# A change to a kernel

A Trainium2 kernel in Tile. Each change is traced through the code before it is run; then its result is given, and at the end why.

## The inputs

From the reference program:

~~~python
kernel_name = 'mk_gnn_ffn_d1_gnn_r8_b6500b'
def setup_inputs(seed: int=0):
    np.random.seed(seed)
    _w = jnp.asarray
    def _rec_inputs():
        import jax
        import jax.numpy as jnp
        _gk = jax.random.key(seed)
        x = -0.0002928 + 1 * jax.random.normal(jax.random.fold_in(_gk, 1), (2048, 256), jnp.float32)
        _s = jax.random.randint(jax.random.fold_in(_gk, 2), (32768,), 0, 2048, jnp.int32)
        _d = jax.random.randint(jax.random.fold_in(_gk, 3), (32768,), 0, 2048, jnp.int32)
        _loop = jnp.arange(2048, dtype=jnp.int32)
        src = jnp.concatenate([_s, _d, _loop])
        dst = jnp.concatenate([_d, _s, _loop])
        _o = jnp.argsort(dst, stable=True)
        src = src[_o]
        dst = dst[_o]
        edge_weight = 0.000469736 + 0.999927 * jax.random.normal(jax.random.fold_in(_gk, 12), (67584,), jnp.float32)
        node_vec1 = jax.random.uniform(jax.random.fold_in(_gk, 13), (2048, 1), jnp.float32, 0.0, 1)
        return (x, src, dst, edge_weight, node_vec1)
    x, src, dst, edge_weight, node_vec1 = _rec_inputs()
    def _L0_gnn_setup():
        import jax, jax.numpy as jnp
        import numpy as np
        IN_FEATURES = 2048
        OUT_FEATURES = 2048
        NNZ = 125000
        BATCH = 256
        key = jax.random.key(seed)
        k1, k2, k3 = jax.random.split(key, 3)
        x = jax.random.normal(k1, (IN_FEATURES, BATCH), dtype=jnp.float32)
        values = jax.random.normal(k2, (NNZ,), dtype=jnp.float32)
        indices = jax.random.randint(k3, (2, NNZ), 0, OUT_FEATURES, dtype=jnp.int64)
        bias = jnp.zeros((OUT_FEATURES, 1), dtype=jnp.float32)
        return {'x': x, 'values': values, 'indices': indices, 'bias': bias}
    _L0_gnn_all = _L0_gnn_setup()
    _L0_gnn_in = {k: v for k, v in _L0_gnn_all.items() if k in ()}
    del _L0_gnn_all
    def _L0_ffn_setup():
        import jax, jax.numpy as jnp
        import numpy as np
        TOP_K = 2
        LN_EPS = 1e-05
        key = jax.random.key(seed)
        ks = jax.random.split(key, 8)
        B, S, D, E, H = (16, 1024, 256, 8, 1024)
        x = jax.random.normal(ks[0], (B, S, D), dtype=jnp.float32)
        Wr = jax.random.normal(ks[1], (D, E), dtype=jnp.float32) * 0.1
        br = jnp.zeros((E,), dtype=jnp.float32)
        ln_g = jnp.ones((E, D), dtype=jnp.float32)
        ln_b = jnp.zeros((E, D), dtype=jnp.float32)
        W1 = jax.random.normal(ks[2], (E, D, H), dtype=jnp.float32) * (1.0 / np.sqrt(D))
        b1 = jnp.zeros((E, H), dtype=jnp.float32)
        W2 = jax.random.normal(ks[3], (E, H, D), dtype=jnp.float32) * (1.0 / np.sqrt(H))
        b2 = jnp.zeros((E, D), dtype=jnp.float32)
        return {'x': x, 'Wr': Wr, 'br': br, 'ln_g': ln_g, 'ln_b': ln_b, 'W1': W1, 'b1': b1, 'W2': W2, 'b2': b2}
    _L0_ffn_all = _L0_ffn_setup()
    _L0_ffn_in = {k: v for k, v in _L0_ffn_all.items() if k in ('Wr', 'br', 'ln_g', 'ln_b', 'W1', 'b1', 'W2', 'b2')}
    del _L0_ffn_all
    return {'x': x, 'src': src, 'dst': dst, 'edge_weight': edge_weight, 'node_vec1': node_vec1, 'L0_ffn_Wr': _L0_ffn_in['Wr'], 'L0_ffn_br': _L0_ffn_in['br'], 'L0_ffn_ln_g': _L0_ffn_in['ln_g'], 'L0_ffn_ln_b': _L0_ffn_in['ln_b'], 'L0_ffn_W1': _L0_ffn_in['W1'], 'L0_ffn_b1': _L0_ffn_in['b1'], 'L0_ffn_W2': _L0_ffn_in['W2'], 'L0_ffn_b2': _L0_ffn_in['b2']}
~~~

## The kernel

This version passes the check below. Parts that the changes do not touch are left out, as marked.

~~~python
# ... lines 1 to 4 stand in the diff
from concourse._compat import with_exitstack
from concourse.bass import ds
from concourse.masks import make_identity
F32 = mybir.dt.float32
BF16 = mybir.dt.bfloat16
F16 = mybir.dt.float16
I32 = mybir.dt.int32
AF = mybir.ActivationFunctionType
OP = mybir.AluOpType
AX = mybir.AxisListType
PSUM = bass.MemoryType.PSUM
DRAM = bass.MemoryType.DRAM
WAITS = mybir.DependencyInfo(mybir.DependencyClass.Sync, mybir.DependencyReason.DATA)
P = 128
EPS = 1e-5
@with_exitstack
def kernel_body(
    ctx: ExitStack,
    tc: tile.TileContext,
    x: bass.AP,
    src: bass.AP,
    dst: bass.AP,
    edge_weight: bass.AP,
    node_vec1: bass.AP,
    Wr: bass.AP,
    br: bass.AP,
    ln_g: bass.AP,
    ln_b: bass.AP,
    W1: bass.AP,
    b1: bass.AP,
    W2: bass.AP,
    b2: bass.AP,
    out: bass.AP,
):
    nc = tc.nc
    N, D = x.shape
    NE, _, H = W1.shape
    E = src.shape[0]
    NB = N // P
    EJ = E // P
    KD = D // P
    KH = H // P
    GC = 2
    NG = N // GC
    GQ = NG // P
    RK = NB * GC
# ... lines 51 to 57 stand in the diff
    NF = (2 * N // P + NE - 1) // TT
    NU = NF + NE
    DX = D + NE
    RW = D + 4
    AHEAD = 2
    EARLY = 3
    consts = ctx.enter_context(tc.tile_pool(name="consts", bufs=1))
    small = ctx.enter_context(tc.tile_pool(name="small", bufs=2))
# ... lines 66 to 106 stand in the diff
    nc.gpsimd.iota(tok1, pattern=[[P, NB], [0, 4]], base=1, channel_multiplier=1,
                   allow_small_or_imprecise_dtypes=True)
    spare_r = consts.tile([P, TT], F32, name="spare_r")
    nc.gpsimd.iota(spare_r, pattern=[[P, TT]], base=N, channel_multiplier=1,
                   allow_small_or_imprecise_dtypes=True)
    seen = consts.tile([P, NE], F32, name="seen")
    nc.gpsimd.iota(seen, pattern=[[NB, NE]], base=0, channel_multiplier=0,
                   allow_small_or_imprecise_dtypes=True)
    lists = consts.tile([P, P], F32, name="lists")
    slot_e = consts.tile([P, NU], F32, name="slot_e")
    tile_0 = consts.tile([P, TT, NU], F32, name="tile_0")
    slot_i = consts.tile([1, NU + 2], I32, name="slot_i")
    xr_d = dram.tile([N + TS, RW], F32, name="xr_d")
    y_d = dram.tile([N + TS, D], F32, name="y_d")
    cols_d = dram.tile([NE, P, KH + 2 * KD], F32, name="cols_d")
# ... lines 122 to 163 stand in the diff
                                op1=OP.add)
    def get_run(q):
        runs[q] = find.tile([P, EJ], I32, name="run", bufs=3)
        nc.gpsimd.indirect_dma_start(
            out=runs[q],
            out_offset=None,
            in_=dst.rearrange("(p j) -> p j", p=P),
# ... lines 171 to 179 stand in the diff
        nc.vector.tensor_scalar(at_i[:, q:q + 1], a, float(E - P), None, op0=OP.min)
        wins[q] = []
        for name, t, dt in (("s", src, I32), ("d", dst, I32), ("w", edge_weight, F32)):
            w = find.tile([P, P], dt, name=f"win_{name}", bufs=3)
            nc.gpsimd.indirect_dma_start(
                out=w,
                out_offset=None,
                in_=one_d(t),
                in_offset=bass.IndirectOffsetOnAxis(ap=at_i[:, q:q + 1], axis=0),
            )
            wins[q].append(w)
    def block_stats(bn, mv, t, blocks):
        for b in blocks:
            nc.vector.bn_stats(bn[:, b, :], t[:, b, :D])
            nc.vector.bn_aggr(mv[:, b, :], bn[:, b, :])
    prep = pool("prep", 2)
# ... lines 196 to 202 stand in the diff
    pair = lambda n: iota_b[:, None, :n].rearrange("p o (n t) -> p o n t", t=2) \
# ... lines 204 to 245 stand in the diff
        hr = hotr.tile([P, GH, 3, RK], BF16, name="hr")
        w = w2[:, g * GH:(g + 1) * GH].rearrange("p g i t -> p (g i) t")
        nc.vector.tensor_tensor(
# ... lines 249 to 411 stand in the diff
                                  none[:, None, :D].to_broadcast([P, TT, D]))
            if n == NH - 3:
# ... lines 414 to 424 stand in the diff
        used_i, min_val=0, max_val=E,
# ... lines 426 to 432 stand in the diff
        for b in range(NB):
            nc.vector.tensor_scalar(acc[:, b, :D], acc[:, b, :D], nv_c[:, b:b + 1], None,
# ... lines 435 to 442 stand in the diff
        ) as ps_any:
            off = anyp.tile([P, NB], F32, name="off", bufs=1)
            nc.gpsimd.iota(off, pattern=[[-P, NB]], base=0, channel_multiplier=0,
                           allow_small_or_imprecise_dtypes=True)
            with tc.For_i(0, E // P, 1) as t:
                cells = []
                for name, a, dt in (("s_t", src, I32), ("d_t", dst, I32),
                                    ("w_t", edge_weight, F32)):
                    cell = anyp.tile([P, 1], dt, name=name)
                    nc.sync.dma_start(cell, by_tile(a)[ds(t, 1)].rearrange("t p o -> (t p) o"))
                    cells.append(cell)
                s_t, d_t, w_t = cells
                g = anyp.tile([P, DX], F32, name="g")
                nc.gpsimd.indirect_dma_start(
                    out=g,
                    out_offset=None,
                    in_=xn_d[:, :],
                    in_offset=bass.IndirectOffsetOnAxis(ap=d_t, axis=0),
                )
                s_f = anyp.tile([P, 1], F32, name="s_f")
                nc.vector.tensor_copy(s_f, s_t)
                s_b = anyp.tile([P, NB], F32, name="s_b")
                nc.vector.tensor_scalar(s_b, off, s_f, None, op0=OP.add)
                for b in range(NB):
                    hot = anyp.tile([P, P], F32, name="hot")
                    nc.vector.tensor_scalar(hot, iota_p, s_b[:, b:b + 1], w_t, op0=OP.is_equal,
                                            op1=OP.mult)
                    ps = ps_any.tile([P, DX], F32, name="ps")
                    nc.tensor.matmul(ps, hot, g, start=True, stop=True)
                    nc.vector.tensor_add(acc[:, b, :], acc[:, b, :], ps)
    right = lambda name, bufs, **k: ctx.enter_context(
        tc.tile_pool(name=name, bufs=bufs, side="right", reuse_waits="tile", **k))
    NA = 10
    wpool = right("wpool", 1)
    slotp = right("slot", 2)
    ps_x = ctx.enter_context(tc.tile_pool(name="ps_x", bufs=1, side="right", space=PSUM))
    ps_r = ctx.enter_context(tc.tile_pool(name="ps_r", bufs=1, side="right", space=PSUM))
    route_s = ctx.enter_context(ExitStack())
    route = route_s.enter_context(
        tc.tile_pool(name="route", bufs=2, side="right", reuse_waits="tile"))
    def new_set(pool, i, n=TT):
        return (
            pool.tile([P, n, RW], F32, name=f"xs{i}"),
            pool.tile([P, KD, H], F32, name=f"w1_{i}"),
            pool.tile([P, KH, D], F32, name=f"w2_{i}"),
            pool.tile([P, KH + 2 * KD], F32, name=f"ec{i}"),
            pool.tile([P, D], F32, name=f"b2_{i}"),
        )
    def new_head(pool, i, n=TT):
        return (
            pool.tile([P, KD, n * P], F32, name=f"xeT{i}"),
            pool.tile([P, n], F32, name=f"wt{i}"),
            pool.tile([P, n, D], F32, name=f"b2w{i}"),
        )
    class Slot:
        def __init__(self, i, n, set_, to, head_, early=False):
            self.i, self.n, self.set, self.to, self.head, self.early = i, n, set_, to, head_, early
    sets = [new_set(wpool, i) for i in range(AHEAD + 1)]
    tos = [wpool.tile([P, TT], I32, name=f"to_i{i}") for i in range(AHEAD + 6)]
# ... lines 502 to 504 left out
    for i in range(EARLY + NF):
        k = i - EARLY if i - EARLY < LAST else i - EARLY + 1
        if k < NF:
            whole.append(Slot(k if i >= EARLY else i, TT, i % len(sets), i % (AHEAD + 2), i % 2,
# ... lines 509 to 512 left out
    with tc.manual_schedule(engines=ALL - {ET.Pool}):
# ... lines 514 to 516 left out
        squares = route.tile([P, NB], F32, name="squares", bufs=1)
        def square(b):
            sq = route.tile([P, D], F32, name="sq")
            nc.scalar.activation(sq, acc[:, b, :D], AF.Square, bias=less_m[:, b:b + 1], scale=1.0,
                                 accum_out=squares[:, b:b + 1])
        def batch(i, b, n):
            return {"i": i, "b": b, "n": n, "full": [P, n, NE]}
        def wide(s, t):
            return t[:, :, None].to_broadcast(s["full"])
        def roots(s):
            s["sd"] = sd2 = route.tile([P, 2, s["n"]], F32, name=f"sd2{s['i']}", bufs=1)
            sq = squares[:, s["b"]:s["b"] + s["n"]]
            nc.scalar.activation(sd2[:, 0, :], sq, AF.Sqrt, bias=eps_sb, scale=1.0 / D)
            nc.scalar.activation(sd2[:, 1, :], sq, AF.Sqrt, bias=eps2_sb, scale=(1.0 + EPS) / D)
        def scales(s):
            b0 = s["b"]
            s["r"] = r = route.tile([P, 2, s["n"]], F32, name=f"r{s['i']}", bufs=1)
            nc.vector.reciprocal(r, s["sd"])
            ms = route.tile([P, s["n"]], F32, name=f"ms{s['i']}", bufs=1)
            nc.vector.tensor_mul(ms, less_m[:, b0:b0 + s["n"]], r[:, 1, :])
            s["rec"] = rec = route.tile([P, s["n"], RW], F32, name=f"rec{s['i']}", bufs=1)
            for j in range(s["n"]):
                nc.scalar.activation(rec[:, j, :D], acc[:, b0 + j, :D], AF.Identity,
                                     bias=ms[:, j:j + 1], scale=r[:, 1, j:j + 1])
            nc.sync.dma_start(y_d[:N, :].rearrange("(b p) d -> p b d", p=P)[:, b0:b0 + s["n"], :],
                              acc[:, b0:b0 + s["n"], :D])
        def logits(s):
            s["z"] = z = route.tile(s["full"], F32, name=f"z{s['i']}", bufs=1)
            nc.vector.tensor_mul(z, acc[:, s["b"]:s["b"] + s["n"], D:], wide(s, s["r"][:, 0, :]))
            nc.vector.tensor_add(z, z, br_sb[:, None, :].to_broadcast(s["full"]))
            s["top"] = route.tile([P, 2, s["n"]], F32, name=f"top{s['i']}", bufs=1)
            s["hit"] = route.tile([P, s["n"], 2, NE], F32, name=f"hit{s['i']}", bufs=1)
        def best(s, i):
            top, hit, rec, z = s["top"], s["hit"], s["rec"], s["z"]
            io = iota_p[:, None, :NE].to_broadcast(s["full"])
            nc.vector.tensor_reduce(top[:, i, :], z, AX.X, OP.max)
            other = route.tile(s["full"], F32, name=f"other{s['i']}", bufs=1)
            nc.vector.tensor_tensor(other, z, wide(s, top[:, i, :]), OP.is_lt)
            nc.vector.scalar_tensor_tensor(other, other, float(NE), io, op0=OP.mult, op1=OP.add)
            nc.vector.tensor_reduce(rec[:, :, D + i], other, AX.X, OP.min)
            nc.vector.tensor_tensor(hit[:, :, i, :], io,
                                    rec[:, :, D + i:D + i + 1].to_broadcast(s["full"]), OP.is_equal)
            if i == 0:
                nc.vector.scalar_tensor_tensor(z, hit[:, :, 0, :], -3.0e38, z, op0=OP.mult,
                                               op1=OP.add)
        def count(s):
# ... lines 563 to 569 left out
            nc.vector.tensor_reduce(more, sel.rearrange("p b e -> p e b"), AX.X, OP.add)
# ... lines 571 to 573 left out
        def sum_counts(s):
# ... lines 575 to 577 left out
            nc.tensor.matmul(pc, ones_b, seen_b[:, None, :].to_broadcast(s["full"]), start=False,
# ... lines 579 to 589 left out
        def set_shares(s):
            e, rec = s["odds"], s["rec"]
            both = route.tile([P, s["n"]], F32, name=f"both{s['i']}", bufs=1)
            nc.vector.tensor_scalar(both, e, 1.0, None, op0=OP.add)
            nc.vector.reciprocal(rec[:, :, D + 2], both)
# ... lines 595 to 640 left out
        def choose_rows(s):
            pt = ps_x.tile([P, KD, TS], F32, name="px")
# ... lines 643 to 713 left out
        nc.gpsimd.iota(tile_0[:, :, :NF], pattern=[[1, TT], [TT, NF]], base=0,
                       channel_multiplier=0, allow_small_or_imprecise_dtypes=True)
        nc.gpsimd.iota(tile_0[:, :, NF:], pattern=[[1, TT], [1, NE]], base=0,
                       channel_multiplier=0, allow_small_or_imprecise_dtypes=True)
        over = route.tile([P, NE], F32, name="over", bufs=1)
        nc.gpsimd.iota(over, pattern=[[-N, NE]], base=P - 1, channel_multiplier=0,
                       allow_small_or_imprecise_dtypes=True)
        enough = route.tile([P, NE], F32, name="enough", bufs=1)
        nc.gpsimd.iota(enough, pattern=[[N, NE]], base=TS, channel_multiplier=0,
                       allow_small_or_imprecise_dtypes=True)
# ... lines 724 to 726 left out
        nc.gpsimd.iota(place1, pattern=[[1, TS]], base=1, channel_multiplier=0,
                       allow_small_or_imprecise_dtypes=True)
        chosen = route.tile([P, NA, TS], F32, name="chosen", bufs=1)
        def get_weights(s, e1, e2, e3, e4):
            xs, w1, w2, ec, b2r = sets[s.set]
# ... lines 732 to 745 left out
        def load_slot(s):
            e = ds(offs[s.i], 1)
            tk = slotp.tile([P, TT], F32, name="tk")
            for t in range(s.n):
                pick = slotp.tile([P, P], F32, name="pick", bufs=1)
                nc.vector.scalar_tensor_tensor(pick, iota_p, tile_0[:, t, s.i:s.i + 1], lists,
                                               op0=OP.is_equal, op1=OP.mult,
                                               accum_out=tk[:, t:t + 1])
            to = slotp.tile([P, TT], F32, name="to")
# ... lines 755 to 760 left out
        def head(s):
            xs = sets[s.set][0]
            pt = ps_x.tile([P, KD, TS], F32, name="px")
# ... lines 764 to 776 left out
        def set_weights(s):
            xs, w1, w2, ec, b2r = sets[s.set]
# ... lines 779 to 787 left out
        def layer_1(s, between={}):
            xs, w1, w2, ec, b2r = sets[s.set]
            xeT = heads[s.head][0]
            hT = slotp.tile([P, KH, TS], F32, name="hT")
            for c in range(KH):
# ... lines 793 to 798 left out
                nc.scalar.activation(hT[:, c, :s.n * P], ph, AF.Gelu, bias=ec[:, c:c + 1],
                                     scale=1.0)
# ... lines 801 to 807 left out
                py = ps_y.tile([P, D], F32, name="py")
# ... lines 809 to 877 left out
        pt = choose_rows(first_b)
# ... lines 879 to 898 left out
        _, offs = nc.values_load_multi_w_load_instructions(
            slot_i[0:1, :NU], engines=[mybir.EngineType.SP], min_val=0, max_val=NE - 1,
            skip_runtime_bounds_check_because="a count of at most NE - 1 ends",
        )
# ... lines 903 to 907 left out
        more_w = ctx.enter_context(tc.tile_pool(name="more_w", bufs=1, reuse_waits="tile"))
# ... lines 909 to 916 left out
    _, (n_whole, n_half) = nc.values_load_multi_w_load_instructions(
        slot_i[0:1, NU:NU + 2], min_val=0, max_val=NF,
        skip_runtime_bounds_check_because="the sums of the experts' slots",
    )
    at = lambda ss, i: ss[i] if i < len(ss) else None
# ... lines 922 to 943 left out
def kernel(**inputs):
# ... lines 945 to 949 left out
    for name in _INS:
        a = np.ascontiguousarray(inputs[name])
        arrays[f"in_{name}"] = a
        args.append(nc.dram_tensor(f"in_{name}", a.shape, mybir.dt.from_np(a.dtype),
                                   kind="ExternalInput").ap())
    args.append(nc.dram_tensor("out_0", (2048, 256), F32, kind="ExternalOutput").ap())
# ... lines 956 to 959 left out
~~~

## The check

Each version is built for the chip and then run in the instruction-level simulator with its race detector on. The run must end, and the outputs must be finite and agree with the reference within bounds. A version can fail by a data race, a semaphore race, a deadlock, NaN or inf, wrong values, a read of memory that it has not written, or a refusal by the build. The simulator fills memory that was never written with NaN and refuses most reads of bytes that still belong to an earlier tile. Tile gives a tile its slot at its first write; tiles of one tag take their slots in the order in which the code first writes them, while other ready work may be reordered; a deadlock over slots is found when the kernel is built. The race detector takes semaphore waits and drains, with what follows from them, as order. Queue order serves between TensorE's matmuls and transposes, except in the row-tile case below; on another engine it does not order a compute instruction's write after an earlier compute instruction's read, whatever the distance. It also counts as data races, when nothing orders them, two engines on one PSUM bank and 32-partition quadrant, reads included; two matmuls from different row tiles of one tiling mode into one bank and quadrant; and two Pool instructions in which different Q7 cores both read or both write the same 16 partitions, the cores being counted from each operand's start partition. A wait on an engine's compute instruction covers its earlier compute instructions. Most reads of SBUF or PSUM bytes last written under another tensor's name are refused, padding included.

## Change 1, to the kernel above

~~~diff
--- before.py
+++ after.py
@@ -1,4 +1,5 @@
 from contextlib import ExitStack
+from functools import partial
 import concourse.bass as bass
 import concourse.tile as tile
 from concourse import mybir
@@ -51,7 +52,13 @@
     GB = P // GC
     GH = GB // 2
     QP = P // RK
-    CB = 4
+    STEP = E // NG
+    BACK = 4 * STEP
+    RUN_0 = 2 * BACK + P
+    GROUPS = (2, 3, 3, 4, 4)
+    CB0 = 7
+    QUOTA = 4
+    LAG = 5
     TS = 256
     TT = TS // P
     SURE = (2 * N // P - NE) // TT
@@ -66,41 +73,78 @@
     dram = ctx.enter_context(tc.tile_pool(name="dram", bufs=1, space=DRAM))
     gnn = ctx.enter_context(ExitStack())
     xpool = gnn.enter_context(tc.tile_pool(name="xpool", bufs=1))
-    first_i = xpool.tile([P, 1], I32, name="first_i")
-    nc.sync.dma_start(first_i, dst.rearrange("(p j) -> p j", p=P)[:, 0:1])
     acc = consts.tile([P, NB, DX], F32, name="acc")
     xv = x.rearrange("(b p) d -> p b d", p=P)
     xn_sb = xpool.tile([P, NB, DX], F32, name="xn_sb")
-    for q in range(4):
+    cols_1 = gnn.enter_context(tc.tile_pool(name="cols_1", bufs=GROUPS[-1]))
+    ps_s = gnn.enter_context(tc.tile_pool(name="ps_s", bufs=2, space=PSUM))
+    edges = gnn.enter_context(ExitStack())
+    cols_0 = edges.enter_context(tc.tile_pool(name="cols_0", bufs=CB0))
+    pool = lambda name, bufs, **k: edges.enter_context(tc.tile_pool(name=name, bufs=bufs, **k))
+    find = pool("find", 1)
+    eps_sb = consts.tile([P, 1], F32, name="eps_sb")
+    nc.vector.memset(eps_sb, EPS)
+    warm_s = small.tile([P, 1], F32, name="warm_s", bufs=1)
+    nc.scalar.activation(warm_s, eps_sb, AF.Sqrt)
+    run_0 = find.tile([P, RUN_0], I32, name="run_0")
+    part = lambda a, o, s, m, n: bass.AP(tensor=a.tensor, offset=a.offset + o, ap=[[s, m], [1, n]])
+    nf = BACK // STEP
+    nc.sync.dma_start(run_0[16:, :], part(dst, 16 * STEP - BACK, STEP, P - 16, RUN_0))
+    nc.scalar.dma_start(run_0[:nf, :], part(dst, 0, 0, nf, RUN_0))
+    nc.scalar.dma_start(run_0[nf:16, :], part(dst, 0, STEP, 16 - nf, RUN_0))
+    first_i = find.tile([P, 1], I32, name="first_i")
+    nc.sync.dma_start(first_i, dst.rearrange("(p j) -> p j", p=P)[:, 0:1])
+    wr_sb = consts.tile([P, KD, NE], F32, name="wr_sb")
+    nv_rows = small.tile([NB, P], F32, name="nv_rows", bufs=1)
+    b1_rows = small.tile([NE * KH, P], F32, name="b1_rows", bufs=1)
+    g_rows = small.tile([NE * KD, P], F32, name="g_rows", bufs=1)
+    be_rows = small.tile([NE * KD, P], F32, name="be_rows", bufs=1)
+    br_sb = consts.tile([P, NE], F32, name="br_sb")
+    def get_x(eng, q):
         s = slice(q * NB // 4, (q + 1) * NB // 4)
-        (nc.sync, nc.scalar)[q % 2].dma_start(acc[:, s, :D], xv[:, s, :])
-    nv_rows = small.tile([NB, P], F32, name="nv_rows", bufs=1)
+        eng.dma_start(acc[:, s, :D], xv[:, s, :])
+    get_x(nc.sync, 0)
+    get_x(nc.scalar, 1)
+    get_x(nc.sync, 2)
+    nc.sync.dma_start(wr_sb, Wr.rearrange("(k p) e -> p k e", p=P))
+    nc.sync.dma_start(b1_rows, b1.rearrange("e (c p) -> (e c) p", p=P))
+    get_x(nc.scalar, 3)
     nc.sync.dma_start(nv_rows, node_vec1.rearrange("(b p) o -> b (p o)", p=P))
-    b1_rows = small.tile([NE * KH, P], F32, name="b1_rows", bufs=1)
-    nc.sync.dma_start(b1_rows, b1.rearrange("e (c p) -> (e c) p", p=P))
-    g_rows = small.tile([NE * KD, P], F32, name="g_rows", bufs=1)
     nc.sync.dma_start(g_rows, ln_g.rearrange("e (k p) -> (e k) p", p=P))
-    be_rows = small.tile([NE * KD, P], F32, name="be_rows", bufs=1)
     nc.sync.dma_start(be_rows, ln_b.rearrange("e (k p) -> (e k) p", p=P))
-    wr_sb = consts.tile([P, KD, NE], F32, name="wr_sb")
-    nc.scalar.dma_start(wr_sb, Wr.rearrange("(k p) e -> p k e", p=P))
-    br_sb = consts.tile([P, NE], F32, name="br_sb")
-    nc.scalar.dma_start(br_sb, bass.AP(tensor=br.tensor, offset=br.offset, ap=[[0, P], [1, NE]]))
+    nc.sync.dma_start(br_sb, bass.AP(tensor=br.tensor, offset=br.offset, ap=[[0, P], [1, NE]]))
+    col0 = consts.tile([P, GQ], F32, name="col0")
+    nc.gpsimd.iota(col0, pattern=[[GC * P, GQ]], base=0, channel_multiplier=GC,
+                   allow_small_or_imprecise_dtypes=True)
+    mid = find.tile([P, GQ], F32, name="mid")
+    nc.gpsimd.iota(mid[:, 0:1], pattern=[[0, 1]], base=-BACK, channel_multiplier=STEP,
+                   allow_small_or_imprecise_dtypes=True)
+    iota_p = consts.tile([P, P], F32, name="iota_p")
+    nc.gpsimd.iota(iota_p, pattern=[[1, P]], base=0, channel_multiplier=0,
+                   allow_small_or_imprecise_dtypes=True)
     ident = consts.tile([P, P], F32, name="ident")
     make_identity(nc, ident)
+    colp = consts.tile([P, GQ], F32, name="colp")
+    nc.vector.tensor_scalar(colp, col0, 1.0, -0.5, op0=OP.mult, op1=OP.add)
+    nc.vector.tensor_scalar(mid[:, 0:1], mid[:, 0:1], 0.0, RUN_0 / 2, op0=OP.max, op1=OP.add)
+    col16 = consts.tile([P, GQ], F32, name="col16")
+    nc.vector.tensor_scalar(col16, col0, -float(NB), None, op0=OP.mult)
+    colm = consts.tile([P, GQ], F32, name="colm")
+    nc.vector.tensor_scalar(colm, col0, -1.0, -0.5, op0=OP.mult, op1=OP.add)
+    c15 = consts.tile([P, 1], F32, name="c15")
+    nc.vector.memset(c15, 1.5)
+    ones = consts.tile([P, P], F32, name="ones")
+    nc.vector.memset(ones, 1.0)
+    iota_b = consts.tile([P, P], BF16, name="iota_b")
+    nc.vector.tensor_copy(iota_b, iota_p)
+    less_b = consts.tile([P, P], BF16, name="less_b")
+    nc.vector.tensor_scalar(less_b, ident, -1.0, None, op0=OP.mult)
     jp = consts.tile([P, P], I32, name="jp")
     nc.gpsimd.iota(jp, pattern=[[1, P]], base=0, channel_multiplier=-1)
     before = consts.tile([P, P], BF16, name="before")
     nc.vector.tensor_scalar(before, jp, 0.0, None, op0=OP.is_gt)
-    ones = consts.tile([P, P], F32, name="ones")
-    nc.vector.memset(ones, 1.0)
     ones_b = consts.tile([P, P], BF16, name="ones_b")
     nc.vector.memset(ones_b, 1.0)
-    iota_p = consts.tile([P, P], F32, name="iota_p")
-    nc.gpsimd.iota(iota_p, pattern=[[1, P]], base=0, channel_multiplier=0,
-                   allow_small_or_imprecise_dtypes=True)
-    eps_sb = consts.tile([P, 1], F32, name="eps_sb")
-    nc.vector.memset(eps_sb, EPS)
     eps2_sb = consts.tile([P, 1], F32, name="eps2_sb")
     nc.vector.memset(eps2_sb, EPS * EPS)
     tok1 = consts.tile([P, NB, 4], F16, name="tok1")
@@ -122,42 +166,21 @@
     none = consts.tile([P, RW], F32, name="none")
     nc.vector.memset(none, 0.0)
     nc.vector.memset(none[:, D:D + 2], -1.0)
-    iota_b = consts.tile([P, P], BF16, name="iota_b")
-    nc.vector.tensor_copy(iota_b, iota_p)
     iota_h = consts.tile([P, P], F16, name="iota_h")
     nc.vector.tensor_copy(iota_h, iota_p)
-    col0 = consts.tile([P, GQ], F32, name="col0")
-    nc.gpsimd.iota(col0, pattern=[[GC * P, GQ]], base=0, channel_multiplier=GC,
-                   allow_small_or_imprecise_dtypes=True)
-    col16 = consts.tile([P, GQ], F32, name="col16")
-    nc.vector.tensor_scalar(col16, col0, -float(NB), None, op0=OP.mult)
-    colm = consts.tile([P, GQ], F32, name="colm")
-    nc.vector.tensor_scalar(colm, col0, -1.0, -0.5, op0=OP.mult, op1=OP.add)
-    colp = consts.tile([P, GQ], F32, name="colp")
-    nc.vector.tensor_scalar(colp, col0, 1.0, -0.5, op0=OP.mult, op1=OP.add)
-    c15 = consts.tile([P, 1], F32, name="c15")
-    nc.vector.memset(c15, 1.5)
-    cols_1 = gnn.enter_context(tc.tile_pool(name="cols_1", bufs=CB))
-    ps_s = gnn.enter_context(tc.tile_pool(name="ps_s", bufs=2, space=PSUM))
-    edges = gnn.enter_context(ExitStack())
-    cols_0 = edges.enter_context(tc.tile_pool(name="cols_0", bufs=CB))
-    pool = lambda name, bufs, **k: edges.enter_context(tc.tile_pool(name=name, bufs=bufs, **k))
-    find = pool("find", 1)
     one_d = lambda t: t.rearrange("(e o) -> e o", o=1)
     wins = [None] * GQ
-    runs = [None] * GQ
+    runs = [run_0] + [None] * (GQ - 1)
     used_q = find.tile([P, GQ], F32, name="used_q")
     blk = find.tile([P, GQ], F32, name="blk")
     blk_i = find.tile([P, GQ], I32, name="blk_i")
-    mid = find.tile([P, GQ], F32, name="mid")
     at = find.tile([P, GQ], F32, name="at")
     at_i = find.tile([P, GQ], I32, name="at_i")
     def find_blocks(pf, q0, q1):
-        less = find.tile([P, GQ, P], F32, name="less")
-        l = less[:, q0:q1, :]
-        nc.vector.tensor_tensor(l, pf[:, None, :].to_broadcast([P, q1 - q0, P]),
+        less = find.tile([P, GQ - 1, P], BF16, name="less")
+        nc.vector.tensor_tensor(less, pf[:, None, :].to_broadcast([P, q1 - q0, P]),
                                 col0[:, q0:q1, None].to_broadcast([P, q1 - q0, P]), OP.is_lt)
-        nc.vector.tensor_reduce(blk[:, q0:q1], l, AX.X, OP.add)
+        nc.vector.tensor_reduce(blk[:, q0:q1], less, AX.X, OP.add)
         nc.vector.tensor_scalar(blk[:, q0:q1], blk[:, q0:q1], -1.0, 0.0, op0=OP.add, op1=OP.max)
         nc.vector.tensor_copy(blk_i[:, q0:q1], blk[:, q0:q1])
         nc.vector.tensor_scalar(mid[:, q0:q1], blk[:, q0:q1], float(EJ), EJ / 2, op0=OP.mult,
@@ -171,9 +194,9 @@
             in_offset=bass.IndirectOffsetOnAxis(ap=blk_i[:, q:q + 1], axis=0),
         )
     def count_before(q):
-        sign = find.tile([P, EJ], BF16, name="sign")
-        nc.scalar.activation(sign, runs[q], AF.Sign, bias=colp[:, q:q + 1], scale=-1.0,
-                             accum_out=at[:, q:q + 1])
+        sign = find.tile([P, RUN_0], BF16, name="sign")
+        nc.scalar.activation(sign[:, :runs[q].shape[1]], runs[q], AF.Sign, bias=colp[:, q:q + 1],
+                             scale=-1.0, accum_out=at[:, q:q + 1])
     def get_win(q):
         a = at[:, q:q + 1]
         nc.vector.scalar_tensor_tensor(a, a, 0.5, mid[:, q:q + 1], op0=OP.mult, op1=OP.add)
@@ -196,7 +219,8 @@
     keys = pool("keys", 3)
     hotl = pool("hotl", 2)
     hotr = pool("hotr", 2)
-    rowsp = pool("rowsp", 3)
+    rowsp = pool("rowsp", 5)
+    sums = pool("sums", 2)
     ps_k = pool("ps_k", 1, space=PSUM)
     ps_a = pool("ps_a", 3, space=PSUM)
     two = lambda t, g, n: t[:, g * GH:(g + 1) * GH, None, :].to_broadcast([P, GH, n // 2, 2])
@@ -204,42 +228,47 @@
                                         .to_broadcast([P, GH, n // 2, 2])
     parts = {}
     def keys_of(q):
-        s_i, d_i, _ = wins[q]
+        s_i, d_i, w = wins[q]
+        b_i = prep.tile([P, P], I32, name="b_i")
+        nc.vector.tensor_scalar(b_i, s_i, 7, None, op0=OP.arith_shift_right)
+        f = prep.tile([P, P], F32, name="f")
+        nc.vector.scalar_tensor_tensor(f, b_i, -float(P), s_i, op0=OP.mult, op1=OP.add)
+        pk = ps_k.tile([P, 4, P], F32, name="pk")
+        nc.tensor.transpose(pk[:, 0, :], f, ident)
+        k2 = keys.tile([P, 2, P, 2], BF16, name="k2")
+        nc.scalar.copy(k2[:, 0], pk[:, 0, :, None].to_broadcast([P, P, 2]))
+        b_f = prep.tile([P, P], F32, name="b_f")
+        nc.scalar.copy(b_f, b_i)
+        nc.tensor.matmul(pk[:, 1, :], b_f, ident, start=True, stop=False)
         cl = prep.tile([P, P], F32, name="cl")
         nc.scalar.activation(cl, d_i, AF.Identity, bias=col16[:, q:q + 1], scale=float(NB))
-        b_i = prep.tile([P, P], I32, name="b_i")
-        nc.vector.tensor_scalar(b_i, s_i, 7, None, op0=OP.arith_shift_right)
-        f = prep.tile([P, 2, P], F32, name="f")
-        nc.vector.scalar_tensor_tensor(f[:, 0, :], b_i, -float(P), s_i, op0=OP.mult, op1=OP.add)
-        nc.vector.tensor_tensor(f[:, 1, :], cl, b_i, OP.add)
-        return f
-    def turn_keys(q, f):
-        pk = ps_k.tile([P, 3, P], F32, name="pk")
-        for i in range(2):
-            nc.tensor.transpose(pk[:, i, :], f[:, i, :], ident)
-        nc.tensor.transpose(pk[:, 2, :], wins[q][2], ident)
+        nc.tensor.matmul(pk[:, 1, :], cl, ident, start=False, stop=True)
+        nc.tensor.matmul(pk[:, 2, :], w, ident, is_transpose=True, start=True, stop=True)
+        nc.scalar.copy(k2[:, 1], pk[:, 1, :, None].to_broadcast([P, P, 2]))
         w2 = keys.tile([P, P, 3, 2], BF16, name="w2")
+        parts[q] = (k2, w2, pk)
         nc.scalar.copy(w2[:, :, 0, :], pk[:, 2, :, None].to_broadcast([P, P, 2]))
-        k2 = keys.tile([P, 2, P, 2], BF16, name="k2")
-        for i in range(2):
-            nc.scalar.copy(k2[:, i], pk[:, i, :, None].to_broadcast([P, P, 2]))
-        parts[q] = (k2, w2, pk[:, 2, :])
+    def next_part(q, i):
+        k2, w2, pk = parts[q]
+        rest = pk[:, 2 + i % 2, :]
+        nc.tensor.matmul(rest, wins[q][2], ident, is_transpose=True, start=True, stop=False)
+        for j in range(i):
+            nc.tensor.matmul(rest, less_b, w2[:, :, j, 0], start=False, stop=(j == i - 1))
+        nc.scalar.copy(w2[:, :, i, :], rest[:, :, None].to_broadcast([P, P, 2]))
+    def count_own(q):
         own = prep.tile([P, P], F32, name="own")
         nc.scalar.activation(own, wins[q][1], AF.Abs, bias=colm[:, q:q + 1], scale=1.0)
         nc.scalar.activation(own, own, AF.Relu, bias=c15, scale=-1.0,
                              accum_out=used_q[:, q:q + 1])
-    def next_part(q, i):
-        k2, w2, rest = parts[q]
-        r = prep.tile([P, P], F32, name=f"r{i}")
-        nc.vector.tensor_tensor(r, rest, w2[:, :, i - 1, 0], OP.subtract)
-        nc.scalar.copy(w2[:, :, i, :], r[:, :, None].to_broadcast([P, P, 2]))
-        parts[q] = (k2, w2, r)
-    def make_hots(n):
-        k2, w2, _ = parts[n // 4]
-        g = n % 4
+    def make_hl(n):
+        k2, g = parts[n // 4][0], n % 4
         hl = hotl.tile([P, GH, P], BF16, name="hl")
         nc.vector.tensor_tensor(hl.rearrange("p g (n t) -> p g n t", t=2),
                                 two(k2[:, 0], g, P), pair(P), OP.is_equal)
+        return hl
+    def make_hr(n):
+        k2, w2, _ = parts[n // 4]
+        g = n % 4
         eq = hotr.tile([P, GH, RK], BF16, name="eq")
         nc.vector.tensor_tensor(eq.rearrange("p g (n t) -> p g n t", t=2),
                                 two(k2[:, 1], g, RK), pair(RK), OP.is_equal)
@@ -249,163 +278,219 @@
             hr.rearrange("p g i (n t) -> p (g i) n t", t=2),
             eq[:, :, None, :].to_broadcast([P, GH, 3, RK]),
             w[:, :, None, :].to_broadcast([P, GH * 3, RK // 2, 2]), OP.mult)
-        return hl, hr
-    def make_cols(n, hl, hr):
+        return hr
+    MH = GH // QP // 2
+    def make_cols(n, i, hl, hr):
+        if i == 0:
+            ads[n] = dram.tile([GH * GC, NB, P], F32, name="ad", bufs=6)
+        ad_v = ads[n].rearrange("(m j) b r -> (j b) m r", m=2 * MH)
+        pa = ps_a.tile([P, MH, P], F32, name="pa")
+        for m in range(MH):
+            for k in range(3):
+                for j in range(QP):
+                    g = (i * MH + m) * QP + j
+                    nc.tensor.matmul(pa[j * RK:(j + 1) * RK, m, :], hr[:, g, k, :],
+                                     hl[:, g, :], start=(k == 0), stop=(k == 2),
+                                     tile_position=(0, j * RK))
+        ar = rowsp.tile([P, MH, P], F32, name="ar")
+        nc.scalar.copy(ar, pa)
+        nc.sync.dma_start(ad_v[:, i * MH:(i + 1) * MH, :], ar)
+    def load_cols(n):
         cb, h = n // 2, n % 2
         if h == 0:
-            ads[cb] = dram.tile([P, NB, P], F32, name="ad", bufs=CB)
-        ad_v = ads[cb].rearrange("(m j) b r -> (j b) m r", m=GB // QP)
-        ar = rowsp.tile([P, GH // QP, P], F32, name="ar")
-        for m0 in range(0, GH // QP, 4):
-            pa = ps_a.tile([P, 4, P], F32, name="pa")
-            for m in range(4):
-                for i in range(3):
-                    for j in range(QP):
-                        g = (m0 + m) * QP + j
-                        nc.tensor.matmul(pa[j * RK:(j + 1) * RK, m, :], hr[:, g, i, :],
-                                         hl[:, g, :], start=(i == 0), stop=(i == 2),
-                                         tile_position=(0, j * RK))
-            nc.scalar.copy(ar[:, m0:m0 + 4, :], pa)
-        nc.sync.dma_start(ad_v[:, h * GH // QP:(h + 1) * GH // QP, :], ar)
-        if h == 1:
-            acs[cb] = (cols_0, cols_1)[cb // CB % 2].tile([P, NB, P], F32, name="ac")
-            nc.sync.dma_start(acs[cb], ads[cb])
+            acs[cb] = (cols_1 if cb in group_of[last_g] else cols_0).tile([P, NB, P], F32,
+                                                                          name="ac")
+        nc.sync.dma_start(acs[cb][h * GH * GC:(h + 1) * GH * GC], ads.pop(n))
+    def product(pa, g, b, c):
+        nc.tensor.matmul(pa[:, b % 2, :DX], acs[c][:, b, :], xn_sb[:, c, :],
+                         start=(c == group_of[g][0]), stop=(c == group_of[g][-1]))
     def dense(g, b):
         pa = ps_s.tile([P, 2, 512], F32, name="py1")
         for i in range(2):
-            for c in range(CB):
-                nc.tensor.matmul(pa[:, i, :DX], acs[g * CB + c][:, b + i, :],
-                                 xn_sb[:, g * CB + c, :], start=(c == 0), stop=(c == CB - 1))
+            for c in group_of[g]:
+                product(pa, g, b + i, c)
         return b, pa
     def add(b, pa):
         nc.vector.tensor_add(acc[:, b:b + 2, :], acc[:, b:b + 2, :], pa[:, :, :DX])
+    def add_first(b, pa):
+        for i in range(2):
+            nc.vector.scalar_tensor_tensor(acc[:, b + i, :D], pa[:, i, :D], nv_c[:, b + i:b + i + 1],
+                                           acc[:, b + i, :D], op0=OP.add, op1=OP.add)
+        nc.vector.tensor_add(acc[:, b:b + 2, D:], acc[:, b:b + 2, D:], pa[:, :, D:DX])
+    def add_far(b, pa):
+        s = sums.tile([P, 2, DX], F32, name="sum")
+        nc.scalar.copy(s, pa[:, :, :DX])
+        nc.gpsimd.dma_start(acc[:, b:b + 2, :], s, accum_op=OP.add)
+    group_of = []
+    for n in GROUPS:
+        c0 = sum(GROUPS[:len(group_of)])
+        group_of.append(range(c0, c0 + n))
+    last_g = len(GROUPS) - 1
     ads, acs = {}, {}
     ET = mybir.EngineType
     ALL = {ET.DVE, ET.Pool, ET.PE, ET.Activation, ET.SP}
     with tc.manual_schedule(engines=ALL):
+        bn = small.tile([P, NB, 6], F32, name="bn", bufs=1)
+        mv = small.tile([P, NB, 2], F32, name="mv", bufs=1)
+        sd = small.tile([P, NB], F32, name="sd", bufs=1)
+        rs = small.tile([P, NB], F32, name="rs", bufs=1)
+        shift = small.tile([P, NB], F32, name="shift", bufs=1)
+        def turn_x(b0):
+            pt = ps_s.tile([P, 2, 512], F32, name="py1").rearrange("p a (b r) -> p (a b) r", r=P)
+            for b in range(4):
+                for k in range(KD):
+                    nc.tensor.transpose(pt[:, KD * b + k, :],
+                                        acc[:, b0 + b, k * P:(k + 1) * P], ident)
+            xT = []
+            for j in range(2):
+                xT.append(rowsp.tile([P, MH, P], F32, name="ar"))
+                nc.scalar.copy(xT[j], pt[:, j * MH:(j + 1) * MH])
+            return xT
+        def weigh_x(b0, xT):
+            pl = ps_s.tile([P, 2, 512], F32, name="py1")
+            for b in range(4):
+                for k in range(KD):
+                    nc.tensor.matmul(pl[:, 0, b * NE:(b + 1) * NE], xT[b // 2][:, KD * (b % 2) + k, :],
+                                     wc[:, k, :], start=(k == 0), stop=(k == KD - 1))
+            nc.scalar.copy(acc[:, b0:b0 + 4, D:],
+                           pl[:, 0, :4 * NE].rearrange("p (b e) -> p b e", e=NE))
+        def turn_columns():
+            tr = ps_k.tile([P, 4, P], F32, name="pk").rearrange("p a b -> p (a b)")
+            nt = NE * KH + 2 * NE * KD + NB
+            cols = consts.tile([P, nt], F32, name="cols")
+            o = 0
+            for rows in (b1_rows, g_rows, be_rows, nv_rows):
+                m = rows.shape[0]
+                nc.tensor.transpose(tr[:, o:o + m], rows, ident[:m, :m])
+                o += m
+            for k in range(KD):
+                nc.tensor.matmul(tr[:, nt:nt + NE], ones, wr_sb[:, k, :], start=(k == 0),
+                                 stop=(k == KD - 1))
+            nc.scalar.copy(cols, tr[:, :nt])
+            wc = consts.tile([P, KD, NE], F32, name="wc")
+            nc.vector.scalar_tensor_tensor(
+                wc, tr[:, None, nt:nt + NE].to_broadcast([P, KD, NE]), -1.0 / D, wr_sb,
+                op0=OP.mult, op1=OP.add)
+            return cols, wc
+        def spread_columns():
+            by_e = consts.tile([P, NE, KH + 2 * KD], F32, name="by_e")
+            o = 0
+            for lo, m in ((0, KH), (KH, KD), (KH + KD, KD)):
+                nc.vector.tensor_copy(by_e[:, :, lo:lo + m],
+                                      cols[:, o:o + NE * m].rearrange("p (e n) -> p e n", n=m))
+                o += NE * m
+            nc.sync.dma_start(cols_d.rearrange("e p c -> p e c"), by_e)
+        def scale_x(b0, n):
+            r = slice(b0, b0 + n)
+            nc.scalar.activation(sd[:, r], mv[:, r, 1], AF.Sqrt, bias=eps_sb, scale=1.0)
+            nc.vector.reciprocal(rs[:, r], sd[:, r])
+            nc.vector.scalar_tensor_tensor(shift[:, r], mv[:, r, 0], -1.0, rs[:, r], op0=OP.mult,
+                                           op1=OP.mult)
+            for b in range(b0, b0 + n):
+                nc.scalar.activation(xn_sb[:, b, :D], acc[:, b, :D], AF.Identity,
+                                     bias=shift[:, b:b + 1], scale=rs[:, b:b + 1])
+        def weighed_x(b0, n):
+            r = slice(b0, b0 + n)
+            nc.vector.tensor_tensor(xn_sb[:, r, D:], acc[:, r, D:],
+                                    rs[:, r, None].to_broadcast([P, n, NE]), OP.mult)
+        count_before(0)
+        get_win(0)
         first = find.tile([P, 1], F32, name="first")
         nc.vector.tensor_copy(first, first_i)
         diag = find.tile([P, P], F32, name="diag")
         nc.vector.tensor_scalar(diag, ident, first, None, op0=OP.mult)
         pf = ps_s.tile([P, 2, 512], F32, name="py1")[:, 0, :P]
         nc.tensor.matmul(pf, ones, diag, start=True, stop=True)
-        find_blocks(pf, 0, 1)
-        get_run(0)
         find_blocks(pf, 1, GQ)
         get_run(1)
-        bn = small.tile([P, NB, 6], F32, name="bn", bufs=1)
-        mv = small.tile([P, NB, 2], F32, name="mv", bufs=1)
-        block_stats(bn, mv, acc, range(0, 4))
-        count_before(0)
-        get_win(0)
-        block_stats(bn, mv, acc, range(4, 8))
+        get_run(2)
+        get_run(3)
+        cols, wc = turn_columns()
+        nv_c = cols[:, NE * (KH + 2 * KD):]
+        block_stats(bn, mv, acc, range(0, 1))
+        keys_of(0)
+        hl = make_hl(0)
+        next_part(0, 1)
+        next_part(0, 2)
+        block_stats(bn, mv, acc, range(1, 3))
+        hots = {0: (hl, make_hr(0))}
         count_before(1)
         get_win(1)
-        get_run(2)
-        get_run(3)
-        block_stats(bn, mv, acc, range(8, 10))
-        turn_keys(0, keys_of(0))
-        f1 = keys_of(1)
-        next_part(0, 1)
-        next_part(0, 2)
-        turn_keys(1, f1)
-        hots = {0: make_hots(0)}
-        late = []
+        xTs = {0: turn_x(0)}
         NH = 2 * NB
+        jobs, sums_due, adds_due = [], [], []
+        ready = 0
+        def more_dense(k):
+            while jobs and k > 0:
+                g, b, c, box = jobs.pop(0)
+                if not box:
+                    box.append(ps_s.tile([P, 2, 512], F32, name="py1"))
+                product(box[0], g, b, c)
+                k -= 1
+                if b % 2 == 1 and c == group_of[g][-1]:
+                    b -= 1
+                    if g == 0:
+                        adds_due.append(partial(add_first, b, box[0]))
+                    elif b // 2 % 8 in FAR:
+                        sums_due.append(partial(add_far, b, box[0]))
+                    else:
+                        adds_due.append(partial(add, b, box[0]))
+        def flush(due):
+            while due:
+                due.pop(0)()
+        FAR = (1, 3, 5)
         for n in range(NH):
-            q = n // 4
+            flush(adds_due)
             if n + 1 < NH:
-                hots[n + 1] = make_hots(n + 1)
-            f = None
-            if n % 4 == 0 and q + 1 < GQ:
-                if q + 2 < GQ:
-                    count_before(q + 2)
-                next_part(q + 1, 1)
-            elif n % 4 == 1 and q + 1 < GQ:
-                if q + 2 < GQ:
-                    get_win(q + 2)
-                    if q + 4 < GQ:
-                        get_run(q + 4)
-                next_part(q + 1, 2)
-            elif n % 4 == 3 and q + 2 < GQ:
-                f = keys_of(q + 2)
-            for p in late:
-                add(*p)
-            late = []
-            make_cols(n, *hots.pop(n))
-            g, k = divmod(n - 2 * CB - 1, 2 * CB)
-            if g >= 0 and k < 2 * CB - 1:
-                for b in range(2 * k, 2 * k + (4 if k == 2 * CB - 2 else 2), 2):
-                    late.append(dense(g, b))
-            if f is not None:
-                turn_keys(q + 2, f)
+                hl = make_hl(n + 1)
+                hots[n + 1] = (hl, make_hr(n + 1))
+            for i in range(2):
+                for s in range(1, GQ):
+                    if n == 4 * s - 2:
+                        next_part(s, i + 1)
+                make_cols(n, i, *hots[n])
+                if i == 0:
+                    flush(sums_due)
+                elif n > 0:
+                    load_cols(n - 1)
+                while ready < last_g and 4 * group_of[ready][-1] + 2 + LAG <= 2 * n + i:
+                    for b in range(0, NB, 2):
+                        box = []
+                        jobs += [(ready, b + j, c, box) for j in range(2) for c in group_of[ready]]
+                    ready += 1
+                more_dense(QUOTA)
+            for s in range(1, GQ):
+                if s > 1:
+                    if n == 4 * s - 7:
+                        count_before(s)
+                    if n == 4 * s - 6:
+                        get_win(s)
+                        if s + 2 < GQ:
+                            get_run(s + 2)
+                if n == 4 * s - 3:
+                    keys_of(s)
+                if n == 4 * s - 1:
+                    count_own(s)
             if n == 0:
-                block_stats(bn, mv, acc, range(10, NB))
-                sd = small.tile([P, NB], F32, name="sd", bufs=1)
-                nc.scalar.activation(sd, mv[:, :, 1], AF.Sqrt, bias=eps_sb, scale=1.0)
-                rs = small.tile([P, NB], F32, name="rs", bufs=1)
-                nc.vector.reciprocal(rs, sd)
-                shift = small.tile([P, NB], F32, name="shift", bufs=1)
-                nc.vector.scalar_tensor_tensor(shift, mv[:, :, 0], -1.0, rs, op0=OP.mult,
-                                               op1=OP.mult)
+                count_own(0)
+                block_stats(bn, mv, acc, range(3, 4))
+                weigh_x(0, xTs.pop(0))
             if n == 1:
-                tr = ps_k.tile([P, 3, P], F32, name="pk").rearrange("p a b -> p (a b)")
-                nt = NE * KH + 2 * NE * KD + NB
-                cols = consts.tile([P, nt], F32, name="cols")
-                o = 0
-                for rows in (b1_rows, g_rows, be_rows, nv_rows):
-                    m = rows.shape[0]
-                    nc.tensor.transpose(tr[:, o:o + m], rows, ident[:m, :m])
-                    o += m
-                for k in range(KD):
-                    nc.tensor.matmul(tr[:, nt:nt + NE], ones, wr_sb[:, k, :], start=(k == 0),
-                                     stop=(k == KD - 1))
-                nc.scalar.copy(cols, tr[:, :nt])
-                nv_c = cols[:, NE * (KH + 2 * KD):]
-                by_e = consts.tile([P, NE, KH + 2 * KD], F32, name="by_e")
-                o = 0
-                for lo, m in ((0, KH), (KH, KD), (KH + KD, KD)):
-                    nc.vector.tensor_copy(by_e[:, :, lo:lo + m],
-                                          cols[:, o:o + NE * m].rearrange("p (e n) -> p e n", n=m))
-                    o += NE * m
-                nc.sync.dma_start(cols_d.rearrange("e p c -> p e c"), by_e)
-                wc = consts.tile([P, KD, NE], F32, name="wc")
-                nc.vector.scalar_tensor_tensor(
-                    wc, tr[:, None, nt:nt + NE].to_broadcast([P, KD, NE]), -1.0 / D, wr_sb,
-                    op0=OP.mult, op1=OP.add)
-            if 2 <= n < 6:
-                for b in range(4 * (n - 2), 4 * (n - 1)):
-                    nc.scalar.activation(xn_sb[:, b, :D], acc[:, b, :D], AF.Identity,
-                                         bias=shift[:, b:b + 1], scale=rs[:, b:b + 1])
-            if 4 <= n < 8:
-                b0 = 4 * (n - 4)
-                pl = ps_s.tile([P, 2, 512], F32, name="py1")
-                for b in range(4):
-                    for k in range(KD):
-                        nc.tensor.matmul(pl[:, 0, b * NE:(b + 1) * NE], xT[:, 2 * b + k, :],
-                                         wc[:, k, :], start=(k == 0), stop=(k == KD - 1))
-                nc.scalar.copy(xn_sb[:, b0:b0 + 4, D:],
-                               pl[:, 0, :4 * NE].rearrange("p (b e) -> p b e", e=NE))
-            if 3 <= n < 7:
-                b0 = 4 * (n - 3)
-                pt = ps_s.tile([P, 2, 512], F32, name="py1").rearrange("p a (b r) -> p (a b) r",
-                                                                       r=P)
-                for b in range(4):
-                    for k in range(KD):
-                        nc.tensor.transpose(pt[:, 2 * b + k, :],
-                                            xn_sb[:, b0 + b, k * P:(k + 1) * P], ident)
-                xT = rowsp.tile([P, GH // QP, P], F32, name="ar")
-                nc.scalar.copy(xT, pt)
-            if 6 <= n < 10:
-                for b in range(4 * (n - 6), 4 * (n - 5)):
-                    nc.scalar.activation(acc[:, b, :D], acc[:, b, :D], AF.Identity,
-                                         bias=nv_c[:, b:b + 1], scale=1.0)
+                scale_x(0, 4)
+                weighed_x(0, 4)
+            if 2 <= n < 5:
+                b0 = 4 * (n - 1)
+                xT = turn_x(b0)
+                block_stats(bn, mv, acc, range(b0, b0 + 4))
+                weigh_x(b0, xT)
+                scale_x(b0, 4)
+                weighed_x(b0, 4)
+            if n == 6:
+                spread_columns()
             if n == 8:
                 less_m = small.tile([P, NB], F32, name="less_m", bufs=1)
                 nc.vector.scalar_tensor_tensor(less_m, mv[:, :, 0], -1.0, nv_c, op0=OP.mult,
                                                op1=OP.subtract)
-                nc.vector.tensor_tensor(acc[:, :, D:], xn_sb[:, :, D:],
-                                        sd[:, :, None].to_broadcast([P, NB, NE]), OP.mult)
                 nc.sync.dma_start(xr_d[N:, :].rearrange("(t p) c -> p t c", p=P),
                                   none[:, None, :].to_broadcast([P, TT, RW]))
                 nc.sync.dma_start(y_d[N:, :].rearrange("(t p) d -> p t d", p=P),
@@ -414,11 +499,16 @@
                 used = small.tile([P, 1], F32, name="used", bufs=1)
                 nc.vector.tensor_reduce(used, used_q, AX.X, OP.add)
                 used_i = small.tile([1, 1], I32, name="used_i", bufs=1)
-                pu = ps_k.tile([P, 3, P], F32, name="pk")[:, 0, :1]
+                pu = ps_k.tile([P, 4, P], F32, name="pk")[:, 0, :1]
                 nc.tensor.matmul(pu, ones, used, start=True, stop=True)
                 nc.vector.tensor_copy(used_i, pu[0:1, :])
-        for p in late:
-            add(*p)
+        load_cols(NH - 1)
+        while jobs:
+            more_dense(2 * max(GROUPS))
+            flush(sums_due)
+            flush(adds_due)
+        flush(sums_due)
+        flush(adds_due)
         late = []
     edges.close()
     _, (n_used,) = nc.values_load_multi_w_load_instructions(
@@ -426,7 +516,6 @@
         skip_runtime_bounds_check_because="a count of edges",
     )
     xn_d = dram.tile([N, DX], F32, name="xn_d")
-    last_g = NB // CB - 1
     with tc.If(n_used < E):
         nc.sync.dma_start(xn_d.rearrange("(b p) d -> p b d", p=P), xn_sb)
         nc.sync.dma_start(acc[:, :, :D], xv)
@@ -435,8 +524,8 @@
                                     op0=OP.add)
         nc.vector.tensor_tensor(acc[:, :, D:], xn_sb[:, :, D:],
                                 sd[:, :, None].to_broadcast([P, NB, NE]), OP.mult)
-        for c in range(CB):
-            nc.vector.memset(acs[last_g * CB + c], 0.0)
+        for c in group_of[last_g]:
+            nc.vector.memset(acs[c], 0.0)
         by_tile = lambda t: t.rearrange("(t p o) -> t p o", p=P, o=1)
         with tc.tile_pool(name="any", bufs=2) as anyp, tc.tile_pool(
             name="ps_any", bufs=2, space=PSUM
~~~

### Trace

**Step 1. Hunks in order.**
- Constants: `STEP`=66, `BACK`=264, `RUN_0`=656, `GROUPS`=(2,3,3,4,4), `CB0`=7, `QUOTA`=4, `LAG`=5.
- Prologue: pools open earlier, `run_0` is loaded by three DMAs, `mid[:, 0:1]` comes from an iota, `less_b` is -identity in bf16, `first_i` moves to `find`.
- `find_blocks` covers q=1..7 with a bf16 `less`; `count_before` takes two run lengths.
- `keys_of`, `next_part`: sums are now formed in PSUM tile `pk` [P,4,P]; `count_own` is now its own function.
- `make_hl`/`make_hr`, `make_cols` by half, `load_cols`, half-size `ar` (5 bufs), half-size `ad` (6 bufs).
- `product`, `add_first`, `add_far` (accumulating DMA through `sums`), job queue.
- LayerNorm and logits run per four blocks; raw logits go straight to `acc[..., D:]`.
- The fallback memsets `group_of[last_g]`.

**Step 2. Does SBUF still fit?** Bytes per partition, padded to 32, while `edges` is open.
- consts: `acc` 16896; `ident`, `iota_p`, `ones`, `jp`, `lists` 2560; `iota_b`, `less_b`, `before`, `ones_b`, `iota_h` 1280; `none` 1056; `cols`, `wc`, `by_e` 896; `tile_0`, `slot_e`, `slot_i` 480; `tok1` 128; the rest 384. Sum 23680.
- small 2912, `xn_sb` 16896, cols_1 4×8192=32768, cols_0 7×8192=57344.
- find: 2624+64+160+1792+6336+4608+1312+32+512=17440.
- prep 5120, keys 7680, hotl 16384, hotr 16384, rowsp 10240, sums 4224.
- Total 211072. The Trainium skill's SBUF page gives about 208 KiB usable, 212992. It fits by about 1,800 bytes, barring const tiles created in left-out lines.

PSUM: `ps_s` 2×2 banks, `ps_k` 1, `ps_a` 3, which makes 8.

**Step 3. Is every row of `run_0` and `mid` right?** Rows 0..3 start at 0. Rows 4..15 start at 66(p-4). Rows 16..127 start at 66p-264. `mid` is max(66p-264, 0)+328, so half the sign sum plus `mid` is start plus the number below. The last window ends at 8774, inside E=67584. A window that misses leaves edges uncounted, and `tc.If(n_used < E)` then takes the fallback. The branches agree on values.

**Step 4. PSUM accumulation in `pk`.** `pk[:, 1]` opens with `b_f` (start=True, stop=False) and closes with `cl`; no other PE instruction stands between them, and PE is under `manual_schedule`. In `next_part` an fp32 transpose with start=True is followed by `less_b` matmuls with start=False. Could the transpose leave the bit clear, so that the matmul overwrites? The skill's PSUM page excepts only 1- and 2-byte transposes; an fp32 transpose did set the bit. The result is wT-w0, then wT-w0-w1, as before. Start flags clear bits elsewhere in the bank, but no other group is open and data stays.

**Step 5. Slots of `pk`, keys, runs, wins.** `turn_columns` reads `tr` before `keys_of(0)`. `keys_of(1)` is at n=1, its `next_part` calls at n=2; for s=7 they are n=25 and 26, `count_own(7)` at 27, `pu` at 29. wins[3] at n=6 needs wins[0], last used by `count_own(0)` at n=0. run 4 at n=2 needs run 1, read before the loop. keys 3 at n=9 needs keys 0, used through n=3. Each release precedes its reuse.

**Step 6. Column halves.** `ad` is [64,16,128], m=8, j=8, (j b)=128 partitions; two halves of MH=4 fill m=0..7. `ads.pop(n)` loads rows 64h..64h+63 of `acs[cb]` one trip later. Both halves of a tile are written before any product: product c starts at half-step 4c+7 for the last c in its group, and its second load is at 4c+5.

**Step 7. cols_0 with 7 slots.** Group 0 runs over half-steps 11..18, group 1 over 23..34, group 2 over 35..46, group 3 from 51. Tile 7 arrives at half-step 31 and needs tile 0, done at 18. Tile 9 at half-step 39 needs tile 2, done at 34. Tile 11 at half-step 47 needs tile 4, done at 34. Tiles 12..15 use cols_1's four slots.

**Step 8. The two `py1` slots.** Group 1 uses six jobs a box: box 3 (far) ends at (14,0), and its copy is flushed at (15,0) before box 5 opens. Groups 0 and 2 behave likewise. Group 3 gets 13 half-steps, 52 jobs: box 5 (b=10, far) ends at (31,0), after that trip's `flush(sums_due)`. Box 6 opens at (31,1). After the loop `more_dense(8)` finishes box 6 and opens box 7 before `flush(sums_due)` writes box 5's copy. Is that a cycle? The copy is an ACT instruction needing only box 5's finished matmuls and a `sums` slot; nothing before it on ACT needs box 7. PE waits for ACT and ACT does not wait for that PE instruction. With per-engine order the copy proceeds while PE waits. A scheduler forcing one order across engines would stick here; printed lines do not show such a rule.

**Step 9. Accumulating DMA races.** `add_far` touches b=2, 6, 10 in groups 1..3. `add_first` wrote those bytes on DVE earlier, which Tile tracks. The skill's DMA page says an accumulate must wait for the earlier one's semaphore. The next accumulate of the same block is three far DMAs later; with two `sums` slots, the preceding copy has already waited for the first DMA's completion, and the Pool trigger waits for a later ACT copy. Order exists even without a direct edge.

**Step 10. Logits and acc.** `weigh_x` puts x·wc in `acc[..., D:]`; wc's columns sum to zero, so the mean and node term drop out. `weighed_x` multiplies by `rs`. All blocks finish by n=4: stats cover 0, 1-2, 3, 4-7, 8-11, 12-15. Products begin at (5,1), and `add_first` at n=6 adds `nv_c` to every block once, replacing the removed ACT pass. Each `add_first` input set has one PSUM tensor.

**Step 11. `ar` slots.** Before the loop xT holds two, n=0 takes two more: four of five, and `weigh_x(0)` frees the first pair. Later trips use xT at once.

**Step 12. Weighing.** No certain fault appears. The riskiest access is box 7's first product while box 5 is undrained; `nc.scalar.copy(s, pa[:, :, :DX])` on ACT, independent of that product, closes it. The next risks are the margin of about 1,800 bytes and the accumulate onto `acc`, ordered by the `sums` reuse. A pass is expected.

Verdict before the run: it passes the check (chance of passing: 72 in 100).

### Result

The version passed the check. It also gave the right result on a Trainium2 chip.

## Why change 1 passed

A near version read memory that it had not written, or went out of bounds:

~~~text
RuntimeError: Attempt to read data for psum tensor py1_2267 (id: 54) accessed memory that's potentially conflicting with
  - py1_2083 (line 426, id: 49)
~~~

From that version to this one:

~~~diff
--- before.py
+++ after.py
@@ -1,3 +1,4 @@
 from contextlib import ExitStack
+from functools import partial
 import concourse.bass as bass
 import concourse.tile as tile
@@ -430,9 +431,9 @@
                     b -= 1
                     if g == 0:
-                        adds_due.append(lambda: add_first(b, box[0]))
+                        adds_due.append(partial(add_first, b, box[0]))
                     elif b // 2 % 8 in FAR:
-                        sums_due.append(lambda: add_far(b, box[0]))
+                        sums_due.append(partial(add_far, b, box[0]))
                     else:
-                        adds_due.append(lambda: add(b, box[0]))
+                        adds_due.append(partial(add, b, box[0]))
         def flush(due):
             while due:
~~~

The place that the near version broke is the binding in `more_dense`. It goes on to later jobs after queueing an add, and so rebinds `b` and `box`. `partial(add, b, box[0])` fixes both at queueing time, before the next `jobs.pop(0)`. Python binds a lambda's free names late; the code decides the case.

In the near version the lambda reads those names at flush. Group 0 has four jobs a box and `QUOTA = 4`, so each call ends on its own box. Group 1 has six. Its fifth call, at (13,1), finishes box 2 (b=4) with two jobs, then puts two products into box 3, both for b=6. `flush(adds_due)` at n=14 therefore runs `add(6, ...)` on box 3, whose second half is unwritten. `pa[:, :, :DX]` reads both halves.

The message fits: a read of `py1_2267` meets bytes of `py1_2083`, an earlier tile of the same tag. With two `ps_s` buffers these are likely box 3 and box 1; the message gives no box numbers. Earlier, the second call's lambda would add box 1 in place of box 0, a wrong value without a bad read (not run on its own).

The other doubtful place, box 7 written before box 5's copy in code order, built and passed.

The trace in hindsight. The forecast was right, but the trace never tested the binding that the near version broke. Step 1 names only "job queue", and step 8 follows boxes and slots as if each queued add held its own. Step 8 does recount correctly: box 3 ends at (14,0) and box 5 opens at (15,0).

Step 10 is false at "`add_first` at n=6 adds `nv_c` to every block once": group 0's boxes end at half-steps 11 to 18, so those adds run from n=6 to n=10.

Step 8's doubt on box 7 rested on a guess about scheduling ("printed lines do not show such a rule"); the pass settles that this version builds. Step 5's "keys 0, used through n=3" is one trip late: `make_hl(3)` and `make_hr(3)`, the last readers, run at n=2; its conclusion stands.

Step 2's 211072 bytes recount, and the pass settles its caveat about left-out lines.

To carry over. When a change queues closures to run later inside a loop that rebinds their names, check that arguments are bound at queueing, and run a case where the quota does not divide the work, as with six jobs a box and four a call.
